# A change to a kernel

A Trainium2 kernel in raw Bass. Each change is traced through the code before it is run; then its result is given, and at the end why.

## The inputs

From the reference program:

~~~python
kernel_name = 'mk_decoder_postln_d2_seqx_r4_bc47c2'
~~~

The reference program's inputs, by name, type and shape:

~~~text
x: float32 [8, 100, 256]
ctx_1024: float32 [8, 361, 256]
mask_Bx1xSxS2_ik1: int32 [8, 1, 100, 361]
L0_attn_Wa_w: float32 [64, 256]
L0_attn_Wa_b: float32 [64]
L0_attn_B_w: float32 [64, 256]
L0_attn_C_w: float32 [256, 64]
L0_attn_D_w: float32 [256, 256]
L0_xattn_Wq: float32 [256, 256]
L0_xattn_bq: float32 [256]
L0_xattn_Wk: float32 [256, 256]
L0_xattn_bk: float32 [256]
L0_xattn_Wv: float32 [256, 256]
L0_xattn_bv: float32 [256]
L0_xattn_Wo: float32 [256, 256]
L0_xattn_bo: float32 [256]
L0_ffn_gate_w: float32 [8, 256]
L0_ffn_expert_w: float32 [8, 256, 256]
L0_ffn_expert_b: float32 [8, 256]
L0_ffn_combine_w: float32 [256, 256]
L1_attn_norm_w: float32 [4, 256]
L1_attn_W_in: float32 [4, 1024, 256]
L1_attn_conv_w: float32 [4, 512, 4]
L1_attn_conv_b: float32 [4, 512]
L1_attn_W_x: float32 [4, 96, 512]
L1_attn_W_dt: float32 [4, 512, 64]
L1_attn_b_dt: float32 [4, 512]
L1_attn_A_log: float32 [4, 512, 16]
L1_attn_D: float32 [4, 512]
L1_attn_W_out: float32 [4, 256, 512]
L1_xattn_Wq: float32 [256, 256]
L1_xattn_bq: float32 [256]
L1_xattn_Wk: float32 [256, 256]
L1_xattn_bk: float32 [256]
L1_xattn_Wv: float32 [256, 256]
L1_xattn_bv: float32 [256]
L1_xattn_Wo: float32 [256, 256]
L1_xattn_bo: float32 [256]
L1_ffn_clip_x: float32 [1]
L1_ffn_clip_down: float32 [1]
L1_ffn_w_gate: float32 [704, 256]
L1_ffn_w_up: float32 [704, 256]
L1_ffn_w_down: float32 [256, 704]
~~~

## The kernel

This version passes the check below. Parts that the changes do not touch are left out, as marked.

~~~python
from contextlib import ExitStack
import concourse.bass as bass
from concourse import mybir
ALU = mybir.AluOpType
ACT = mybir.ActivationFunctionType
F32 = mybir.dt.float32
BF16 = mybir.dt.bfloat16
I32 = mybir.dt.int32
AX = mybir.AxisListType
RMAX = bass.bass_isa.ReduceOp.max
B, S, D = 8, 100, 256
SK = 361
T = B * S
# ... lines 14 to 16 left out
H, DK = 16, 16
KC = 3
SKP = KC * P
E, TOP = 8, 2
NL = 4
DI = 512
CD = DI // P
RK, NS, DC = 64, 16, 4
G = 2
GB = B // G
GT = GB * S
I = 704
# ... lines 29 to 32 left out
CLIP_EPS = 1e-12
# ... lines 34 to 41 left out
QUAD = 4
QUADS = H // QUAD
# ... lines 44 to 47 left out
BX, HS = 3, 4
DVE_C = (0, 3, 4, 5, 7, 8, 10, 11, 13, 14, 15)
RESET = 1e30
SLOWEST = 1e-27
AT = {
# ... lines 53 to 59 stand in the diff
    "C": 4,
    "SM": 5,
    "O": 6,
    "N1": 6,
    "N1e": 8,
    "XT": 9,
    "LG": 10,
    "G": 11,
    "E": (10, 11, 12, 13),
    "M": (11, 12, 13, 14),
    "MT": 16,
    "CM": 17,
# ... lines 72 to 89 stand in the diff
    "gN": 4,
    "aH": 5,
    "pT": 7,
    "aT": 6,
    "pX": (9, 9, 8, 8, 15, 15, 16, 16),
# ... lines 95 to 124 left out
AHEAD = {
# ... lines 126 to 142 left out
def wait(eng, sem, value):
    if isinstance(value, int) and value <= 0:
        return
    eng.wait_ge(sem, value)
# ... lines 147 to 180 left out
        self.es = region.take(2 * QUAD, SKP)
        self.aT = region.take(2, QUAD * KC * S)
        self.cT = region.take(2, 4 * S)
# ... lines 184 to 190 left out
        self.mb = region.take(2, SK + 1, dtype=BF16)
        self.vm = region.take(2, SK)
def decoder(nc, inp, out):
    ctx = ExitStack()
    with ctx:
# ... lines 196 to 199 left out
        ps = ctx.enter_context(nc.psum_tensor("ps", [P, 8, 512], F32))
# ... lines 201 to 204 left out
        identb = sb("identb", [P, P], BF16)
# ... lines 206 to 216 left out
        arena = sb("arena", [P, WORDS])
# ... lines 218 to 310 left out
        hstat = sb("hstat", [P, 2, 5, QUAD])
        anyv = sb("anyv", [P, 4])
        astep, vstep = Steps(nc.scalar, act_steps), Steps(nc.vector, dve_steps)
        N_CONST = 17
# ... lines 315 to 320 stand in the diff
            return (k + 1,) if r == 0 and 0 <= k + 1 < B else ()
# ... lines 322 to 342 stand in the diff
            return 0 <= n < B * QUADS
        class Attn:
            def __init__(self, layer, rows):
                self.layer = layer
                self.steps = STEPS if layer == 0 else STEPS[H:]
                self.share = 1 if layer == 0 else 2
# ... lines 349 to 366 left out
                self.s_full = sem(n + "s_full")
                self.max_ready = sem(n + "max_ready")
                self.exp_ready = sem(n + "exp_ready")
                self.rs_ready = sem(n + "rs_ready")
                self.prob_ready = [sem(n + "prob_ready0"), sem(n + "prob_ready1")]
                self.av_full = sem(n + "av_full")
                self.cT_ready = sem(n + "cT_ready")
# ... lines 374 to 376 left out
                self.th_ready = sem(n + "th_ready")
                self.so_free = sem(n + "so_free")
                self.mask_ready = sem(n + "mask_ready")
# ... lines 380 to 386 stand in the diff
                        yield n // QUADS, f"T{n % QUADS}{i - 1}"
                    for b, c in keys_at(g, self.layer):
# ... lines 389 to 425 stand in the diff
                return RING + self.place[b, name] % 3
            def made(self, b, name):
                if (b, name) not in self.place:
                    return m_full
                return self.prod_full
            def wait_full(self, eng, b, name):
                if (b, name) not in self.place:
                    p_full(eng, ROUNDS - 1, "a" + name)
                else:
                    eng.wait_ge(self.prod_full, self.place[b, name] + 1)
            def wait_free(self, eng, b, name):
# ... lines 437 to 440 left out
                if self.layer == 1 and k in (1, 2):
                    out_read_wait(eng, ROUNDS - 1)
                wait(eng, self.prod_free[k % 3], k // 3)
# ... lines 444 to 452 left out
        attn = [Attn(0, front_rows), Attn(1, back_rows)]
# ... lines 454 to 479 left out
        def step(ins):
            vstep.mark(ins)
            vstep.settle()
# ... lines 483 to 486 left out
        def norm_start(par, z, whole=True, table=stat):
            V = nc.vector
            st = table[0:S, par]
# ... lines 490 to 497 left out
        def norm_root(pool, par, many=1, table=stat):
            G_ = nc.gpsimd
            st = table[0:S, par:par + many]
# ... lines 501 to 513 left out
        def norm_end(dve, par, z, dst, done, again=False):
            norms.ended += not again
            st = stat[0:S, par]
            dve.wait_ge(n_root, norms.ended)
            nc.vector.tensor_scalar(dst, z, st[:, 6:7], st[:, 9:10], ALU.subtract, ALU.mult).then_inc(done, 1)
# ... lines 519 to 525 left out
        def mm(outp, lhsT, rhs, first, last):
            return nc.tensor.matmul(outp, lhsT, rhs, start=first, stop=last)
        def pe_k(pe, a, b, par, c):
            if c == 0:
                half = 8 * (a.layer + 1)
                pe.wait_ge(a.ctx_in[par], half * b + half * (2 - par))
            n = f"K{c}"
            a.wait_free(pe, b, n)
            o = ps[:, a.bank(b, n), 0:SK]
            for k in range(KD):
                last = mm(o, wk[:, k, c * P:(c + 1) * P], a.ctxT[:, par, k], k == 0, k == KD - 1)
            last.then_inc(a.made(b, n), 1)
        def pe_v(pe, a, b, par, kc):
            n = f"V{kc}"
            a.wait_free(pe, b, n)
            o = ps[0:rows(kc), a.bank(b, n), 0:D]
            for k in range(KD):
                last = mm(o, a.ctxT[:, par, k, kc * P:kc * P + rows(kc)], wv[:, k, :], k == 0, k == KD - 1)
            last.then_inc(a.made(b, n), 1)
# ... lines 545 to 558 left out
        def pe_scores(pe, a, n):
            if a.layer == 0 and n == 0:
                pe.wait_ge(xt_ready, B)
            b, qd = divmod(n, QUADS)
            par = b % 2
            if qd == 0:
                for name in ("K1", "Q0", "Q1"):
                    a.wait_read(pe, b, name)
                if a.layer == 1:
                    pe.wait_ge(a.mask_ready, b + 1)
            if a.layer == 1 and n == 0:
                pe.wait_ge(m_scan, 2 * UNITS * ROUNDS)
                wait_c(pe, UNITS * ROUNDS - 1)
            wait(pe, a.exp_ready, n * QUAD)
# ... lines 573 to 582 stand in the diff
            a.wait_free(pe, b, name)
            for k in range(QUAD):
                i, kc = divmod(r * QUAD + k, KC)
                if k == 0 or kc == 0:
                    pe.wait_ge(a.prob_ready[i // 2], 2 * n + i % 2 + 1)
                last = nc.tensor.transpose(ps[:, a.bank(b, name), k * S:(k + 1) * S],
                                           a.es[0:S, (n * QUAD + i) % 8, kc * P:(kc + 1) * P], ident[0:S, 0:S])
            last.then_inc(a.prod_full, 1)
        def pe_values(pe, a, n):
            b, qd = divmod(n, QUADS)
            for r in range(KC):
                a.wait_read(pe, b, f"T{qd}{r}")
            if qd == 0:
                a.wait_read(pe, b, "V2")
                wait(pe, a.cT_ready, b)
            share = a.share
            for kc in range(KC):
                for i in range(QUAD):
                    last = mm(ps[32 * i:32 * i + 32, 4, qd // share * S:(qd // share + 1) * S],
                              a.vv[:, b % 2, kc * H + head_of(qd, i), :],
                              a.aT[:, n % 2, (i * KC + kc) * S:(i * KC + kc + 1) * S],
                              kc == 0 and qd % share == 0, kc == KC - 1 and qd % share == share - 1)
            last.then_inc(a.av_full, 1)
        def pe_sums(pe, a, b):
            pe.wait_ge(a.cT_ready, b + 1)
            a.wait_free(pe, b, "SM")
            mm(ps[:, a.bank(b, "SM"), 0:4 * S], spread, a.cT[:, b % 2], True, True).then_inc(a.prod_full, 1)
        def pe_o(pe, a, b, par):
            if a.layer == 0:
                a.wait_read(pe, b, "SM")
            else:
                pe.wait_ge(a.cT_ready, b + 1)
            a.wait_free(pe, b, "O")
# ... lines 616 to 626 left out
        def pe_logits(pe, a, b, par):
            a.wait_read(pe, b, "XT")
            a.wait_free(pe, b, "LG")
# ... lines 630 to 632 left out
        def pe_experts(pe, a, b, par, j):
# ... lines 634 to 640 left out
            mm(o, ones3[0:3, :], exb3[0:3, j * 2 * D:(j + 1) * 2 * D], False, True).then_inc(a.prod_full, 1)
        def pe_combine(pe, a, b, par):
            a.wait_read(pe, b, "MT")
            a.wait_free(pe, b, "CM")
            for k in range(KD):
                last = mm(ps[0:S, a.bank(b, "CM"), 0:D], mxT[:, par, k * S:(k + 1) * S], cmw[:, k, :], k == 0, k == KD - 1)
            last.then_inc(a.prod_full, 1)
        def pe_attn(pe, a, steps):
            for g in steps:
                n, i = divmod(g, QUAD)
# ... lines 651 to 667 stand in the diff
                        pm_turn(pe, 0)
                    for e in range(2 * CD):
                        if g == AHEAD["pX"][e]:
                            pm_in(pe, 0, e)
                    if g == AHEAD["pB"]:
                        pm_dbc(pe, 0)
                    for c in range(CD):
                        if g == AHEAD["pD"][c]:
# ... lines 676 to 680 left out
                    for b in fin(g, AT["XT"]):
                        pe.wait_ge(a.x_ready, b + 1)
                        pe_turn(pe, a, b, "XT", a.x2[0:S, b % 2])
                    for b in fin(g, AT["LG"]):
                        pe_logits(pe, a, b, b % 2)
                    for j in range(E // 2):
                        for b in fin(g, AT["E"][j]):
                            pe_experts(pe, a, b, b % 2, j)
                    for b in fin(g, AT["MT"]):
                        pe.wait_ge(a.so_free, 4 * (b + 1))
# ... lines 691 to 710 stand in the diff
            for k in range(KD):
                mm(ps[0:S, YBANK[b], 0:D], xT0[:, k, b * S:(b + 1) * S], dw_[:, k, :], k == 0, False)
        def pe_xt(pe, b):
# ... lines 714 to 716 left out
            elif b == 0:
# ... lines 718 to 721 left out
                                           ident[0:S, 0:S])
            last.then_inc(xt_full, 1)
        def act_k(act, a, b, par, c):
# ... lines 725 to 731 stand in the diff
            n, i = divmod(v, QUAD)
            act.wait_ge(a.max_ready, 2 * n + i // 2 + 1)
            nc.scalar.activation(a.es[0:S, v % 8, 0:SK], ps[0:S, i, 0:SK], ACT.Exp,
                                 bias=hstat[0:S, n % 2, 0, i:i + 1], scale=1.0,
                                 accum_out=hstat[0:S, n % 2, 1, i:i + 1]).then_inc(a.exp_ready, 1)
        def act_probs(act, a, n, r):
            b, qd = divmod(n, QUADS)
            name = f"T{qd}{r}"
            a.wait_full(act, b, name)
            wait(act, a.av_full, n - 1)
            nc.scalar.activation(a.aT[:, n % 2, r * QUAD * S:(r + 1) * QUAD * S], ps[:, a.bank(b, name), 0:QUAD * S],
                                 ACT.Copy).then_inc(a.freed(b, name), 1)
        def act_turn(act, a, b, name, dst, scale=1.0):
            a.wait_full(act, b, name)
            nc.scalar.activation(dst, ps[:, a.bank(b, name), 0:KD * S], ACT.Copy, scale=scale).then_inc(a.freed(b, name), 1)
        def act_attn(act, a, steps):
            for g in steps:
                n, i = divmod(g, QUAD)
                for b in fin(g, AT["C"]):
                    act.wait_ge(a.av_full, (b + 1) * QUADS)
                    w = QUADS // a.share * S
                    nc.scalar.activation(a.cT[:, b % 2, 0:w], ps[:, 4, 0:w], ACT.Copy).then_inc(a.cT_ready, 1)
# ... lines 754 to 759 left out
                if a.layer == 0:
# ... lines 761 to 789 left out
                    for b in fin(g, AT["LG"]):
                        st = stat[0:S, b % 2]
                        act.wait_ge(a.lg_ready, b + 1)
                        nc.scalar.activation(probs[0:S, b % 2], ps[0:S, a.bank(b, "LG"), 0:E], ACT.Exp,
                                             bias=st[:, 12:13], scale=1.0,
                                             accum_out=st[:, 13:14]).then_inc(a.freed(b, "LG"), 1)
                    for j in range(E // 2):
                        for b in fin(g, AT["E"][j]):
                            a.wait_full(act, b, f"E{j}")
                            wait(act, a.so_free, b * 4 + j - 1)
                            nc.scalar.activation(so[0:S, j % 2], ps[0:S, a.bank(b, f"E{j}"), :], ACT.Tanh,
                                                 scale=0.5).then_inc(a.th_ready, 1)
                    if g == AHEAD["aU"]:
# ... lines 803 to 833 stand in the diff
        def pool_attn(pool, a):
# ... lines 835 to 843 stand in the diff
                        nc.gpsimd.tensor_tensor(x_tok[:, b, :], x_tok[:, b, :], bob[:, :], ALU.add).then_inc(xo_ready, 1)
                    for at in ("N1", "N2"):
                        for b in fin(g, AT[at]):
                            norm_root(pool, b % 2)
                    if g == AHEAD["gN"]:
# ... lines 849 to 857 left out
                    if g == AHEAD["gB"][1]:
                        pool.wait_ge(a.so_free, 4 * B)
                        gm_bx(pool, 1)
                else:
                    for b in pre(g, AT["1x"]):
# ... lines 863 to 869 stand in the diff
            def cast(k, n):
                G_.tensor_scalar(exp3[:, k], exb, 1.0, 1.0, ALU.mult, ALU.mult).then_inc(a_bias, 1)
                pool.wait_ge(a_bias, n)
# ... lines 873 to 891 left out
        def dve_v(dve, a, b, par, kc):
# ... lines 893 to 895 left out
            if kc == 0:
                wait(dve, a.av_full, (b - 1) * QUADS)
# ... lines 898 to 904 left out
        def dve_q(dve, a, b, par):
            for c in range(KD):
                n = f"Q{c}"
# ... lines 908 to 911 left out
                    head_rows[:, :].rearrange("p (h o) -> p h o", o=1).to_broadcast([P, 2, S]), ALU.add,
                    ALU.mult).then_inc(a.freed(b, n), 1)
# ... lines 914 to 932 stand in the diff
            n, i = divmod(g, QUAD)
            if i == 0 and has_quad(n):
                dve_max(dve, a, n, 0)
            if i == 0 and has_quad(n - 1):
                dve_scale(dve, a, n - 1, 2, 2)
            if i == 0 and has_quad(n):
# ... lines 939 to 944 stand in the diff
            nc.vector.scalar_tensor_tensor(c, ps[:, a.bank(b, "SM"), 0:4 * S], 2.0, c, ALU.add,
                                           ALU.mult).then_inc(a.freed(b, "SM"), 1)
        def dve_gates(dve, a, b, par):
            st = stat[0:S, par]
            pr = probs[0:S, par]
            a.wait_read(dve, b, "LG")
            step(nc.vector.reciprocal(st[:, 14:15], st[:, 13:14]))
# ... lines 952 to 959 left out
            nc.vector.scalar_tensor_tensor(pr, st[:, 16:24], float(TOP), pr, ALU.is_lt, ALU.mult).then_inc(gates_ready, 1)
            dve.wait_ge(gates_ready, b + 1)
        def dve_mix(dve, a, b, par, j):
            m, pr = mx[0:S, par], probs[0:S, par]
            dve.wait_ge(a.th_ready, b * 4 + j + 1)
            nc.vector.scalar_tensor_tensor(so[0:S, j % 2], so[0:S, j % 2], 1.0, ps[0:S, a.bank(b, f"E{j}"), :],
                                           ALU.add, ALU.mult).then_inc(a.freed(b, f"E{j}"), 1)
            a.wait_read(dve, b, f"E{j}")
            for e in (2 * j, 2 * j + 1):
# ... lines 969 to 972 left out
                ins = nc.vector.scalar_tensor_tensor(m, src, pr[:, e:e + 1], m, ALU.mult, ALU.add)
# ... lines 974 to 978 left out
        def dve_resid(dve, a, b):
            z = a.zt[0:S, b % 2]
            a.wait_full(dve, b, "O")
            dve.wait_ge(xo2 if a.layer == 1 else xo_ready, b + 1)
            nc.vector.tensor_tensor(z, ps[0:S, a.bank(b, "O"), 0:D], x_tok[:, b, :],
                                    ALU.add).then_inc(a.freed(b, "O"), 1)
            a.wait_read(dve, b, "O")
            norm_start(b % 2, z)
        def query_rows(dve, a, b):
            t = a.x1[0:S, b % 2]
            p_read(dve, ROUNDS - G + b // GB, f"O{b % GB // 2}")
            if b >= 2:
                a.wait_read(dve, b - 2, "XT")
                dve.wait_ge(xo2, b - 1)
            step(nc.vector.tensor_tensor(t, x_tok[:, b, :], xm[:, b, :], ALU.add))
            norm_start(b % 2, t)
# ... lines 995 to 1003 stand in the diff
                if a.layer == 0:
                    for b in pre(g, AT["Qc"]):
                        dve_q(dve, a, b, b % 2)
                    for k in range(2):
                        if g == AHEAD["vC"][k]:
                            vm_conv_first(dve, 2 * k)
                    for b in fin(g, AT["SM"]):
# ... lines 1011 to 1015 left out
                    for b in fin(g, AT["LG"]):
                        a.wait_full(dve, b, "LG")
                        V.tensor_reduce(stat[0:S, b % 2, 12:13], ps[0:S, a.bank(b, "LG"), 0:E], AX.X, ALU.max,
                                        negate=True).then_inc(a.lg_ready, 1)
# ... lines 1020 to 1024 left out
                    for b in fin(g, AT["N2"]):
                        z = a.zt[0:S, b % 2]
                        a.wait_full(dve, b, "CM")
                        V.tensor_tensor(z, ps[0:S, a.bank(b, "CM"), 0:D], a.x2[0:S, b % 2],
                                        ALU.add).then_inc(a.freed(b, "CM"), 1)
                        a.wait_read(dve, b, "CM")
# ... lines 1031 to 1036 left out
                    for b in fin(g, AT["N2e"]):
                        norm_end(dve, b % 2, a.zt[0:S, b % 2], x_tok[:, b, :], a.y_ready)
                        dve.wait_ge(a.y_ready, b + 1)
                        V.tensor_copy(xm[:, b, :], x_tok[:, b, :]).then_inc(a.out_ready, 1)
                else:
                    for b in pre(g, AT["1x"]):
# ... lines 1043 to 1053 stand in the diff
                    if g == H * (B - 1) + 10:
# ... lines 1055 to 1061 stand in the diff
                        V.tensor_copy(x_tok[:, b, :], a.x2[0:S, b % 2]).then_inc(a.out_ready, 1)
        ld_w, ld_wo = sem("ld_w"), sem("ld_wo")
        m_rs, m_rstd, m_h = sem("m_rs"), sem("m_rstd"), sem("m_h")
# ... lines 1065 to 1076 left out
        ROUNDS = G * NL
# ... lines 1078 to 1092 left out
        def p_full(eng, m, n):
            if first(m, n):
                attn[0].wait_full(eng, 0, "m" + n)
            else:
                eng.wait_ge(m_full, place[m, n] + 1)
        def p_free(eng, m, n):
            if first(m, n):
                attn[0].wait_free(eng, 0, "m" + n)
            else:
                wait(eng, m_free[place[m, n] % 2], place[m, n] // 2)
        def p_read(eng, m, n):
            if first(m, n):
                attn[0].wait_read(eng, 0, "m" + n)
# ... lines 1106 to 1161 left out
        def mam_sync(sp):
# ... lines 1163 to 1165 left out
            attn[0].wait_full(sp, B - 1, "O")
            sp_rows_in(sp, 0, 0)
            sp.wait_ge(attn[0].out_ready, B)
# ... lines 1169 to 1181 left out
        def pm_turn(pe, m):
            pe.wait_ge(m_h, m + 1)
            for k in range(KD):
# ... lines 1185 to 1188 left out
                last.then_inc(p_made(m, f"T{k}"), 1)
# ... lines 1190 to 1216 left out
        def pm_dt(pe, m, c):
# ... lines 1218 to 1221 left out
            mm(ps[:, p_bank(m, n), 0:GT], w_dt[0:RK, c * P:(c + 1) * P], dbc[0:RK, :], True, True).then_inc(p_made(m, n), 1)
        def pm_reduce(pe, unit):
            m, u = divmod(unit, UNITS)
            c, nq = divmod(u, NQ)
            if nq == 0:
                wait(pe, m_y2, CD * m + c - 1)
# ... lines 1228 to 1235 left out
        def pm_out(pe, m, h):
            pe.wait_ge(ld_wo, 16 * (m // G + 1))
            pe.wait_ge(m_y2, CD * (m + 1))
            n = f"O{h}"
            p_free(pe, m, n)
            for b in (2 * h, 2 * h + 1):
                o = ps[0:S, p_bank(m, n), (b % 2) * D:(b % 2 + 1) * D]
                mm(o, ident[0:S, 0:S], xm[:, (m % G) * GB + b, :], True, False)
                for c in range(CD):
                    last = mm(o, y2[:, c, b * S:(b + 1) * S], w_out[:, c, :], False, c == CD - 1)
            last.then_inc(m_full, 1)
        def guest_pe(pe, u):
# ... lines 1248 to 1259 left out
            if u == LAST["pQ"]:
                a.wait_read(pe, 0, "XT")
# ... lines 1262 to 1269 left out
        def guest_pool(pool, u):
# ... lines 1271 to 1276 left out
            if u == LAST["gX"]:
                norm_root(pool, 0)
                pool.wait_ge(n_root, norms.rooted)
                st = stat[0:S, 0]
# ... lines 1281 to 1566 left out
        def gm_bx(pool, unit):
# ... lines 1568 to 1571 left out
            wait(pool, m_scan, 2 * (unit - BX + 1))
# ... lines 1573 to 1583 left out
        def mam_pool(pool):
            pool.wait_ge(attn[0].out_ready, B)
# ... lines 1586 to 1607 left out
        def vm_conv(dve, m, g, c0):
            dve.wait_ge(m_acc, 2 * m + CD)
            for s in range(1, DC):
                for c in (c0, c0 + 1):
# ... lines 1612 to 1615 left out
                    ins = nc.vector.scalar_tensor_tensor(a3, x3, cvw[:, k:k + 1], a3, ALU.mult, ALU.add)
# ... lines 1617 to 1622 left out
        def vm_conv_first(dve, c0):
            dve.wait_ge(m_acc, c0 + 2)
            for s in range(1, DC):
                for c in (c0, c0 + 1):
# ... lines 1627 to 1629 left out
                    ins = nc.vector.scalar_tensor_tensor(a3, x3, cvw[:, k:k + 1], a3, ALU.mult, ALU.add)
# ... lines 1631 to 1636 left out
        def vm_first(dve):
            attn[0].wait_read(dve, B - 1, "E3")
# ... lines 1639 to 1653 left out
        def vm_unit(dve, unit):
            wait(dve, m_red, unit - HS + 1)
# ... lines 1656 to 1666 left out
        def mam_dve(dve):
            dve.wait_ge(attn[0].out_ready, B)
# ... lines 1669 to 1688 left out
        def attn1_sync(sp):
            a = attn[1]
            sp.wait_ge(m_y2, CD * (ROUNDS - 1))
            for b in range(2):
                load_ctx(sp, a, b, b)
            sp.wait_ge(m_y2, CD * ROUNDS)
# ... lines 1695 to 1698 left out
            for b in range(B):
                sp.wait_ge(f_out, b + 1)
                sp.dma_start(out[b], fo[0:S, b % 4]).then_inc(f_stored[b % 4], 16)
# ... lines 1702 to 1711 stand in the diff
            nc.gpsimd.memset(a.es[0:S, :, SK:SKP], 0.0).then_inc(m_zero, 1)
            gp_residual(pool, a, 0)
            pool_attn(pool, a)
# ... lines 1715 to 1720 stand in the diff
            vstep.settle()
            vstep.mark(nc.vector.tensor_scalar(anyv[0:S, par:par + 1], anyv[0:S, 2 + par:3 + par], -1.0, 1.0,
                                               ALU.mult, ALU.add))
            nc.vector.tensor_scalar(a.mb[0:S, par, 0:SK], v, MASKED, None, ALU.mult).then_inc(a.mask_ready, 1)
            dve.wait_ge(a.mask_ready, b + 1)
        def attn1_dve(dve):
            a = attn[1]
# ... lines 1728 to 1765 left out
        def pe_peak(pe, k):
# ... lines 1767 to 1769 left out
            mm(ps[:, 7, P:P + 1], ones_row[:, :], top[:, k:k + 1], True, True).then_inc(f_amaxed, 1)
        def ffn_pe(pe):
            pe.wait_ge(attn[1].out_ready, B)
            attn[1].wait_read(pe, B - 1, "FT")
# ... lines 1774 to 1779 left out
            for n in range(FU):
# ... lines 1781 to 1783 left out
                wait(pe, f_sil, n - DEEP + 1)
                wait(pe, f_h, n - DEEP + 1)
# ... lines 1786 to 1800 left out
        def act_ffn_weights(act):
            for j in range(4):
                act.wait_ge(f_wt, j + 1)
                w = (wgT, wuT)[j // 2]
                nc.scalar.activation(w[:, j % 2], ps[:, j, :].bitcast(BF16)[:, 0:I], ACT.Copy).then_inc(f_wtc, 1)
            for half in range(2):
                act.wait_ge(f_wt, 5 + half)
                nc.scalar.activation(wdT[0:IP, 4 * half:4 * half + 4].rearrange("p c d -> p (c d)"),
                                     ps[0:IP, half, :].bitcast(BF16), ACT.Copy).then_inc(f_wtc, 1)
        def ffn_act(act):
# ... lines 1811 to 1813 left out
            for n in range(FU):
# ... lines 1815 to 1822 left out
                wait(act, f_h, n - DEEP + 1)
# ... lines 1824 to 1831 left out
            for b in range(B):
# ... lines 1833 to 1835 left out
                st = stat8[0:S, b]
                nc.scalar.activation(fo[0:S, b % 4], zpair[b // 2 % 3][:, b % 2], ACT.Identity, bias=st[:, 11:12],
                                     scale=st[:, 9:10]).then_inc(f_out, 1)
        def ffn_pool(pool):
# ... lines 1840 to 1845 left out
            for p in range(B // 2):
                norm_root(pool, 2 * p, 2, stat8)
                st = stat8[0:S, 2 * p:2 * p + 2]
# ... lines 1849 to 1854 left out
        def quantise_weight(dve, part):
            V = nc.vector
# ... lines 1857 to 1871 left out
            V.tensor_scalar(q[:, h], f[:, h], -ROUND, None, ALU.add).then_inc(f_wq, 1)
# ... lines 1873 to 1886 left out
        def ffn_dve(dve):
            V = nc.vector
            step(V.memset(amx_in, 0.0))
            step(V.memset(unround, -ROUND))
            V.tensor_reduce(amx_in[0:S, 0:1], axm[0:S, :], AX.X, ALU.max).then_inc(f_amax, 1)
            dve_peak(dve, 0)
            activation_scale(dve, 0, sx, rx)
            attn[1].wait_read(dve, B - 1, "FT")
            for g in range(G):
                x = xT5[:, :, g * GT:(g + 1) * GT]
                step(V.tensor_scalar(x, x, rx, ROUND, ALU.mult, ALU.add))
                V.tensor_scalar(x, x, ROUND + QMAX, ROUND - QMAX - 1, ALU.min, ALU.max).then_inc(f_xr, 1)
                if g == 0:
                    vstep.mark(V.tensor_scalar(su, su, sx[0:IP], None, ALU.mult))
                    V.tensor_scalar(sg, sg, sx[0:IP], None, ALU.mult).then_inc(f_sg, 1)
# ... lines 1902 to 1912 left out
            V.tensor_reduce(amx_in[0:IP, 1:2], hmx, AX.X, ALU.max).then_inc(f_amax, 1)
            dve_peak(dve, 1)
            activation_scale(dve, 1, shx, rhx)
            for n in range(FU):
                g, c = divmod(n, IC)
                h = hh[0:IP, c, g * GT:(g + 1) * GT]
                V.tensor_scalar(h, h, rhx[0:IP], ROUND, ALU.mult, ALU.add).then_inc(f_r1, 1)
# ... lines 1920 to 2134 left out
~~~

## The check

Each version is built for the chip and then run in the instruction-level simulator with its race detector on. The run must end, and the outputs must be finite and agree with the reference within bounds. A version can fail by a data race, a semaphore race, a deadlock, NaN or inf, wrong values, a read of memory that it has not written, or a refusal by the build. The simulator fills memory that was never written with NaN and refuses most reads of bytes that still belong to an earlier tile.

## Change 1, to the kernel above

~~~diff
--- before.py
+++ after.py
@@ -53,7 +53,7 @@
     "K": (0, 1),
     "K1": (6, 7),
     "V0": (2, 3, 4),
-    "V": ((8, 18, 19), (10, 13, 14)),
+    "V": (8, 18, 19),
     "Q": 9,
     "Qc": 9,
     "xo": 14,
@@ -72,18 +72,18 @@
     "N2": 17,
     "N2e": 20,
     "1k": (3, 5),
-    "1x": 2,
+    "1K": (0, 4),
+    "1V": (5, 10, 12),
+    "1m": 2,
+    "1x": 3,
     "1xe": 5,
-    "1XT": 7,
-    "1XTc": 7,
-    "1Q": 9,
-    "1Qc": 9,
-    "1O": 5,
-    "1N": 6,
-    "1Ne": 8,
-    "1A": 9,
-    "1FT": 11,
-    "1FTc": 11,
+    "1XT": 9,
+    "1Q": 14,
+    "1O": (8, 5),
+    "1N": (9, 6),
+    "1Ne": (13, 8),
+    "1A": (17, 9),
+    "1FT": (16, 11),
     "pO": 2,
     "aK": 2,
     "aQ": 4,
@@ -315,6 +315,7 @@
         N_ATTN, N_ATTN1, N_MOE = 8, 7 + 2 * QUAD, 3
         YBANK, YBEHIND = (4, 5, 0, 1, 4, 0, 1, 4), (None, None, None, None, 0, 2, 3, 4)
         STEPS = range(-H, H * (B + 1) + 6)
+        LAST_QUADS = range((B + 1) * QUADS + 1)
         EARLY, REST = STEPS[:5], STEPS[5:]
         def pre(g, at):
             k, r = divmod(g - at, H)
@@ -322,21 +323,34 @@
         def fin(g, at):
             k, r = divmod(g - at, H)
             return (k - 1,) if r == 0 and 0 <= k - 1 < B else ()
+        def ended(g, name):
+            yield from (b for b in fin(g, AT[name][0]) if b < B - 1)
+            yield from (b for b in fin(g, AT[name][1]) if b == B - 1)
         def keys_at(g, layer):
             for c in range(KD):
-                for b in pre(g, AT["K"][c]):
-                    if b != 1 or layer == 0:
+                if layer == 0:
+                    for b in pre(g, AT["K"][c]):
                         yield b, c
-                if layer == 1 and g == AT["K1"][c]:
+                    continue
+                for b in pre(g, AT["1K"][c]):
+                    if b > 1:
+                        yield b, c
+                if g == AT["K1"][c]:
                     yield 1, c
         def values_at(g, layer):
             for kc in range(KC):
+                if layer == 1:
+                    for b in pre(g, AT["1V"][kc]):
+                        yield b, kc
+                    continue
                 for b in pre(g, AT["V0"][kc]):
                     if b == 0:
                         yield b, kc
-                for b in pre(g, AT["V"][layer][kc]):
+                for b in pre(g, AT["V"][kc]):
                     if b > 0:
                         yield b, kc
+        def quad_steps(n):
+            return range(QUAD * n, QUAD * n + QUAD)
         def has_head(v):
             return 0 <= v < B * H
         def has_quad(n):
@@ -380,7 +394,25 @@
                 self.out_ready = sem(n + "out_ready")
                 self.place = {k: n for n, k in enumerate(self.order())}
             def order(self):
-                L0 = self.layer == 0
+                if self.layer == 1:
+                    for n in LAST_QUADS:
+                        for g in quad_steps(n):
+                            for b, c in keys_at(g, 1):
+                                yield b, f"K{c}"
+                            for b, kc in values_at(g, 1):
+                                yield b, f"V{kc}"
+                            for b in pre(g, AT["1XT"]):
+                                yield b, "XT"
+                            for b in pre(g, AT["1Q"]):
+                                yield from ((b, "Q0"), (b, "Q1"))
+                            for b in ended(g, "1O"):
+                                yield b, "O"
+                            for b in ended(g, "1FT"):
+                                yield b, "FT"
+                        if has_quad(n - 1):
+                            for r in range(KC):
+                                yield (n - 1) // QUADS, f"T{(n - 1) % QUADS}{r}"
+                    return
                 for g in self.steps:
                     n, i = divmod(g - QUAD, QUAD)
                     if i and has_quad(n):
@@ -389,37 +421,27 @@
                         yield b, f"K{c}"
                     for b, kc in values_at(g, self.layer):
                         yield b, f"V{kc}"
-                    if L0:
-                        for b in pre(g, AT["Q"]):
-                            yield from ((b, "Q0"), (b, "Q1"))
-                        if g == AHEAD["pT"]:
-                            yield from ((0, "mT0"), (0, "mT1"))
-                        for e in range(2 * CD):
-                            if g == AHEAD["pX"][e]:
-                                yield 0, f"mX{e}"
-                        if g == AHEAD["pB"]:
-                            yield 0, "mDB"
-                        for c in range(CD):
-                            if g == AHEAD["pD"][c]:
-                                yield 0, f"mD{c}"
-                        for name in ("SM", "O", "XT", "LG"):
-                            for b in fin(g, AT[name]):
-                                yield b, name
-                        for j in range(E // 2):
-                            for b in fin(g, AT["E"][j]):
-                                yield b, f"E{j}"
-                        for name in ("MT", "CM"):
-                            for b in fin(g, AT[name]):
-                                yield b, name
-                    else:
-                        for b in pre(g, AT["1XT"]):
-                            yield b, "XT"
-                        for b in pre(g, AT["1Q"]):
-                            yield from ((b, "Q0"), (b, "Q1"))
-                        for b in fin(g, AT["1O"]):
-                            yield b, "O"
-                        for b in fin(g, AT["1FT"]):
-                            yield b, "FT"
+                    for b in pre(g, AT["Q"]):
+                        yield from ((b, "Q0"), (b, "Q1"))
+                    if g == AHEAD["pT"]:
+                        yield from ((0, "mT0"), (0, "mT1"))
+                    for e in range(2 * CD):
+                        if g == AHEAD["pX"][e]:
+                            yield 0, f"mX{e}"
+                    if g == AHEAD["pB"]:
+                        yield 0, "mDB"
+                    for c in range(CD):
+                        if g == AHEAD["pD"][c]:
+                            yield 0, f"mD{c}"
+                    for name in ("SM", "O", "XT", "LG"):
+                        for b in fin(g, AT[name]):
+                            yield b, name
+                    for j in range(E // 2):
+                        for b in fin(g, AT["E"][j]):
+                            yield b, f"E{j}"
+                    for name in ("MT", "CM"):
+                        for b in fin(g, AT[name]):
+                            yield b, name
             def bank(self, b, name):
                 if (b, name) not in self.place:
                     return p_bank(ROUNDS - 1, "a" + name)
@@ -573,10 +595,13 @@
             for i in range(QUAD):
                 r = slice(32 * i, 32 * i + 32)
                 last = mm(ps[0:S, i, 0:SK], a.qm[r, par, qd], a.kT[r, par, qd // 2], True, a.layer == 0)
-            if a.layer == 1:
-                for i in range(QUAD):
-                    last = mm(ps[0:S, i, 0:SK], identb[0:S, 0:S], a.mb[0:S, par, 0:SK], False, True)
-            last.then_inc(a.s_full, 1)
+            if a.layer == 0:
+                last.then_inc(a.s_full, 1)
+                return
+            for i in range(QUAD):
+                last = mm(ps[0:S, i, 0:SK], identb[0:S, 0:S], a.mb[0:S, par, 0:SK], False, True)
+                if i % 2:
+                    last.then_inc(a.s_full, 1)
         def pe_probs(pe, a, n, r):
             b, qd = divmod(n, QUADS)
             name = f"T{qd}{r}"
@@ -651,17 +676,15 @@
                 if i == 0:
                     if has_quad(n):
                         pe_scores(pe, a, n)
-                    if a.layer == 1 and n < 2:
-                        pm_out(pe, ROUNDS - 1, n)
                     if has_quad(n - 2):
                         pe_values(pe, a, n - 2)
                 elif has_quad(n - 1):
                     pe_probs(pe, a, n - 1, i - 1)
                 for b, c in keys_at(g, a.layer):
                     pe_k(pe, a, b, b % 2, c)
-                for b, kc in values_at(g, a.layer):
+                for b, kc in values_at(g, 0):
                     pe_v(pe, a, b, b % 2, kc)
-                if a.layer == 0:
+                if True:
                     for b in pre(g, AT["Q"]):
                         pe_q(pe, a, b, b % 2)
                     if g == AHEAD["pT"]:
@@ -691,20 +714,35 @@
                         pe_turn(pe, a, b, "MT", mx[0:S, b % 2])
                     for b in fin(g, AT["CM"]):
                         pe_combine(pe, a, b, b % 2)
-                else:
+        def pe_attn_last(pe, a):
+            for n in LAST_QUADS:
+                if has_quad(n):
+                    pe_scores(pe, a, n)
+                if n < 2:
+                    pm_out(pe, ROUNDS - 1, n)
+                if has_quad(n - 2):
+                    pe_values(pe, a, n - 2)
+                for g in quad_steps(n):
+                    for b, c in keys_at(g, 1):
+                        pe_k(pe, a, b, b % 2, c)
+                    for b, kc in values_at(g, 1):
+                        pe_v(pe, a, b, b % 2, kc)
                     for b in pre(g, AT["1XT"]):
                         pe.wait_ge(a.in_ready, b + 1)
                         pe_turn(pe, a, b, "XT", a.x1[0:S, b % 2])
                     for b in pre(g, AT["1Q"]):
                         a.wait_read(pe, b, "XT")
                         pe_q(pe, a, b, b % 2)
-                    for b in fin(g, AT["1O"]):
+                    for b in ended(g, "1O"):
                         pe_o(pe, a, b, b % 2)
                     if g == H * B + 6:
                         pe_ffn_weights(pe)
-                    for b in fin(g, AT["1FT"]):
+                    for b in ended(g, "1FT"):
                         pe.wait_ge(a.x_ready, b + 1)
                         pe_turn(pe, a, b, "FT", a.x2[0:S, b % 2])
+                if has_quad(n - 1):
+                    for r in range(KC):
+                        pe_probs(pe, a, n - 1, r)
         def pe_direct(pe, b):
             if YBEHIND[b] is not None:
                 pe.wait_ge(z1_ready, YBEHIND[b] + 1)
@@ -725,7 +763,7 @@
             n = f"K{c}"
             a.wait_full(act, b, n)
             if c == 0:
-                wait(act, a.s_full, (b - 1) * QUADS)
+                wait(act, a.s_full, (b - 1) * QUADS * (a.layer + 1))
             nc.scalar.activation(a.kT[:, par, c], ps[:, a.bank(b, n), 0:SK], ACT.Identity,
                                  bias=bk[:, c:c + 1], scale=1.0).then_inc(a.freed(b, n), 1)
         def act_exp(act, a, v):
@@ -803,31 +841,46 @@
                         am_unit(act, 0)
                     for b in fin(g, AT["MT"]):
                         act_turn(act, a, b, "MT", mxT[:, b % 2], 0.5)
-                else:
+        def act_attn_last(act, a):
+            for n in LAST_QUADS:
+                for g in quad_steps(n):
+                    if has_head(g):
+                        act_exp(act, a, g)
+                for g in quad_steps(n):
+                    for b in fin(g, AT["C"]):
+                        act.wait_ge(a.av_full, (b + 1) * QUADS)
+                        w = QUADS // a.share * S
+                        nc.scalar.activation(a.cT[:, b % 2, 0:w], ps[:, 4, 0:w], ACT.Copy).then_inc(a.cT_ready, 1)
                     for h in range(2):
                         if g == AT["1k"][h]:
                             am_keep(act, ROUNDS - 1, 1, h)
-                    for b in pre(g, AT["1XTc"]):
+                    for b, c in keys_at(g, 1):
+                        act_k(act, a, b, b % 2, c)
+                    for b in pre(g, AT["1XT"]):
                         act_turn(act, a, b, "XT", a.x2T[:, b % 2])
                     if g == H * B + 8:
                         act_ffn_weights(act)
-                    for b in fin(g, AT["1FTc"]):
+                    for b in ended(g, "1FT"):
                         a.wait_full(act, b, "FT")
                         nc.scalar.activation(xT5[:, :, b * S:(b + 1) * S],
                                              ps[:, a.bank(b, "FT"), 0:KD * S].rearrange("p (k t) -> p k t", k=KD),
                                              ACT.Copy).then_inc(a.freed(b, "FT"), 1)
+                if has_quad(n - 1):
+                    for r in range(KC):
+                        act_probs(act, a, n - 1, r)
         def act_xt(act, b):
             act.wait_ge(xt_full, b + 1)
             nc.scalar.activation(qT_in[:, :, b * S:(b + 1) * S],
                                  ps[:, 2 + b % 2, 0:KD * S].rearrange("p (k t) -> p k t", k=KD),
                                  ACT.Copy).then_inc(xt_ready, 1)
-        def pool_scale(pool, a, n, i, k):
-            pool.wait_ge(a.rs_ready, 2 * n + i // 2 + 1)
-            for j in range(i, i + k):
+        def pool_scale(pool, a, n):
+            pool.wait_ge(a.rs_ready, n + 1)
+            bp = n // QUADS % 2
+            for j in range(QUAD):
                 e = a.es[0:S, (n * QUAD + j) % 8, 0:SK]
                 rs = hstat[0:S, n % 2, 2, j:j + 1]
                 ready = a.prob_ready[j // 2]
-                nc.gpsimd.tensor_scalar(e, e, rs, 1.0, ALU.mult, ALU.mult).then_inc(ready, 1)
+                nc.gpsimd.tensor_scalar(e, e, rs, anyv[0:S, bp:bp + 1], ALU.mult, ALU.mult).then_inc(ready, 1)
         def gp_residual(pool, a, b):
             pool.wait_ge(a.in_ready, b + 1)
             nc.gpsimd.tensor_tensor(x_tok[:, b, :], a.x1[0:S, b % 2], bob[:, :], ALU.add).then_inc(xo2, 1)
@@ -835,9 +888,7 @@
             for g in a.steps:
                 n, i = divmod(g, QUAD)
                 if a.layer == 1 and i == 0 and has_quad(n - 1):
-                    pool_scale(pool, a, n - 1, 2, 2)
-                if a.layer == 1 and i == 2 and has_quad(n):
-                    pool_scale(pool, a, n, 0, 2)
+                    pool_scale(pool, a, n - 1)
                 if a.layer == 0:
                     for b in pre(g, AT["xo"]):
                         pool.wait_ge(xt_full, b + 1)
@@ -863,7 +914,7 @@
                         norm_root(pool, b % 2)
                     for b in pre(g, AT["1xe"]):
                         gp_residual(pool, a, b)
-                    for b in fin(g, AT["1N"]):
+                    for b in ended(g, "1N"):
                         norm_root(pool, b % 2)
         def pool_bias_parts(pool):
             G_ = nc.gpsimd
@@ -914,19 +965,17 @@
         def dve_scale(dve, a, n, i, k):
             dve.wait_ge(a.exp_ready, n * QUAD + i + k)
             st = hstat[0:S, n % 2]
-            if a.layer == 0:
-                step(nc.vector.reciprocal(st[:, 2, i:i + k], st[:, 1, i:i + k]))
-                for j in range(i, i + k):
-                    e = a.es[0:S, (n * QUAD + j) % 8, 0:SK]
-                    nc.vector.tensor_scalar(e, e, st[:, 2, j:j + 1], CLIP_EPS, ALU.mult,
-                                            ALU.max).then_inc(a.prob_ready[j // 2], 1)
-            else:
-                step(nc.vector.reciprocal(st[:, 3, i:i + k], st[:, 1, i:i + k]))
-                bp = n // QUADS % 2
-                nc.vector.tensor_scalar(st[:, 2, i:i + k], st[:, 3, i:i + k], anyv[0:S, bp:bp + 1], None,
-                                        ALU.mult).then_inc(a.rs_ready, 1)
+            step(nc.vector.reciprocal(st[:, 2, i:i + k], st[:, 1, i:i + k]))
+            for j in range(i, i + k):
+                e = a.es[0:S, (n * QUAD + j) % 8, 0:SK]
+                nc.vector.tensor_scalar(e, e, st[:, 2, j:j + 1], CLIP_EPS, ALU.mult,
+                                        ALU.max).then_inc(a.prob_ready[j // 2], 1)
+        def dve_sums_last(dve, a, n):
+            dve.wait_ge(a.exp_ready, n * QUAD + QUAD)
+            st = hstat[0:S, n % 2]
+            nc.vector.reciprocal(st[:, 2, 0:QUAD], st[:, 1, 0:QUAD]).then_inc(a.rs_ready, 1)
         def dve_max(dve, a, n, i):
-            dve.wait_ge(a.s_full, n + 1)
+            dve.wait_ge(a.s_full, n + 1 if a.layer == 0 else 2 * n + i // 2 + 1)
             nc.vector.tensor_reduce(hstat[0:S, n % 2, 0, i:i + 2], ps[0:S, i:i + 2, 0:SK], AX.X, ALU.max,
                                     negate=True).then_inc(a.max_ready, 1)
         def dve_quad(dve, a, g):
@@ -939,6 +988,12 @@
                 dve_max(dve, a, n, 2)
             if i == 2 and has_quad(n):
                 dve_scale(dve, a, n, 0, 2)
+        def dve_quad_last(dve, a, n):
+            if has_quad(n - 1):
+                dve_sums_last(dve, a, n - 1)
+            if has_quad(n):
+                dve_max(dve, a, n, 0)
+                dve_max(dve, a, n, 2)
         def dve_sums(dve, a, b):
             a.wait_full(dve, b, "SM")
             c = a.cT[:, b % 2]
@@ -995,9 +1050,12 @@
         def dve_attn(dve, a, steps):
             V = nc.vector
             for g in steps:
-                dve_quad(dve, a, g)
+                if a.layer == 0:
+                    dve_quad(dve, a, g)
+                elif g % QUAD == 0:
+                    dve_quad_last(dve, a, g // QUAD)
                 if a.layer == 1:
-                    for b in pre(g, 2):
+                    for b in pre(g, AT["1m"]):
                         dve_mask(dve, a, b, b % 2)
                 for b, kc in values_at(g, a.layer):
                     dve_v(dve, a, b, b % 2, kc)
@@ -1043,11 +1101,11 @@
                         query_rows(dve, a, b)
                     for b in pre(g, AT["1xe"]):
                         norm_end(dve, b % 2, a.x1[0:S, b % 2], a.x1[0:S, b % 2], a.in_ready)
-                    for b in fin(g, AT["1N"]):
+                    for b in ended(g, "1N"):
                         dve_resid(dve, a, b)
-                    for b in fin(g, AT["1Ne"]):
+                    for b in ended(g, "1Ne"):
                         norm_end(dve, b % 2, a.zt[0:S, b % 2], a.x2[0:S, b % 2], a.x_ready)
-                    for b in pre(g, AT["1Qc"]):
+                    for b in pre(g, AT["1Q"]):
                         dve_q(dve, a, b, b % 2)
                     if g >= H + 3 and (g - H - 3) % 8 == 0 and (g - H - 3) // 8 < 9:
                         quantise_weight(dve, (g - H - 3) // 8)
@@ -1055,7 +1113,7 @@
                         step(V.memset(onesf[:, :], 1.0))
                         vstep.mark(V.tensor_scalar(dgs[:, 0], ident[:, :], sd[:, 0:1], None, ALU.mult))
                         V.tensor_scalar(dgs[:, 1], ident[:, :], sd[:, 1:2], None, ALU.mult).then_inc(f_diag, 1)
-                    for b in fin(g, AT["1A"]):
+                    for b in ended(g, "1A"):
                         dve.wait_ge(a.x_ready, b + 1)
                         vstep.mark(V.tensor_reduce(axm[0:S, b:b + 1], a.x2[0:S, b % 2], AX.X, ALU.max,
                                                    apply_absolute_value=True))
@@ -1702,10 +1760,9 @@
             for k in range(4):
                 sp.wait_ge(f_stored[k], 16 * B // 4)
         def attn1_pe(pe):
-            a = attn[1]
-            pe_attn(pe, a, a.steps)
+            pe_attn_last(pe, attn[1])
         def attn1_act(act):
-            act_attn(act, attn[1], attn[1].steps)
+            act_attn_last(act, attn[1])
         def attn1_pool(pool):
             a = attn[1]
             pool.wait_ge(m_bx, UNITS * ROUNDS)
@@ -1715,6 +1772,9 @@
         def dve_mask(dve, a, b, par):
             dve.wait_ge(a.ctx_in[par], 16 * b + 16 * (2 - par))
             v = a.vm[0:S, par]
+            if b >= 2:
+                for ready in a.prob_ready:
+                    dve.wait_ge(ready, 2 * QUADS * (b - 1))
             vstep.mark(nc.vector.tensor_scalar(v, a.mk[0:S, par], 0.0, None, ALU.is_equal))
             vstep.settle()
             vstep.mark(nc.vector.tensor_reduce(anyv[0:S, 2 + par:3 + par], v, AX.X, ALU.min))
~~~

### Trace

1. Diff inventory, in order:
- `AT`: layer-1 times move; `V` becomes flat; new `1K`, `1V`, `1m`; `1O/1N/1Ne/1A/1FT` become pairs.
- `LAST_QUADS` = range(37), `ended`, `keys_at`, `values_at`, `quad_steps`.
- `order()`: a new layer-1 sequence for the three-bank ring (`prod_full`, `prod_free`).
- `pe_scores`: layer 1 increments `s_full` twice per quad.
- `pe_attn` keeps layer 0; `pe_attn_last` is new.
- `act_k`: the `s_full` threshold is scaled. `act_attn_last` is new.
- `pool_scale`: a whole quad, `anyv` as second scalar, `rs_ready` once per quad.
- DVE: `dve_sums_last`, the `dve_max` threshold, `dve_quad_last`, moved steps.
- `dve_mask`: new waits on `prob_ready`.

2. Does `order()` match PE issue? PE per quad n: scores, `pm_out` for n<2, values(n-2), then per step K, V, XT, Q, O, FT, then `pe_probs(n-1)` r=0..2. `order()` yields K, V, XT, Q0, Q1, O, FT, then T0..T2 of n-1. First trip, n=0: K at g=0 gives b=1, dropped by `if b > 1`; nothing is yielded. n=1: g=5 V0 of b=1 (place 0), g=6 K0 (1), g=7 K1 (2), then T00..T02 (3,4,5). Last: n=33 g=133 O of b=7; n=34 g=139 FT of b=7, inside 0..147. For b=6, FT falls at g=128. The lists agree.

3. First ring uses. Places 1 and 2 call `out_read_wait(eng, ROUNDS - 1)`. The visible reader candidate is `am_keep` at g=3 and g=5; ACT reaches g=5 before its `act_k` at g=6, and PE issued `pm_out(1)` before both, so no cycle shows. Bank RING (place 0) has no such wait; PE had passed `m_scan`, `wait_c`, `m_y2 >= CD * (m + 1)`, and at scores(1) `exp_ready >= 4`. The bodies of `out_read_wait` and `p_bank` are left out.

4. `s_full`. All four score matmuls, then mask matmuls i=0..3, incrementing at i=1 and i=3. `dve_max` waits 2n+1 for banks 0-1 and 2n+2 for banks 2-3. Matmuls complete in program order, by the Trainium skill's TensorE page, so at 2n+1 banks 0-1 are final and PE writes only 2-3: no shared bank. The next scores wait `exp_ready >= 4n`, and each exp followed its max. Layer 0 retains one increment and n+1.

5. `kT` reuse. `act_k` for b=2 waits (2-1)*4*2=8 = quads 0..3 of b=0. For b=7 it waits 48, quads 0..23, issued well before PE quad 24 at g=96. Both match. Could `dve_q`, whose waits are left out, be weakened by the doubled count? At g=16(b-1)+14 DVE has already run `dve_max` for quad 4b-1, hence `s_full >= 8b`, which covers every reader of `qm` for b-2.

6. Exponentials, sums, scaling. DVE quad n: `exp_ready >= 4n` then reciprocal of quad n-1, `rs_ready` = n; Pool waits (n-1)+1 = n. `hstat[..,2]` of parity n is rewritten only after exps(n), which follow scores(n), which follow `pe_probs(n-2)`, which waited on both `prob_ready` semaphores up to 2(n-2)+2. Thus Pool had finished reading. The same chain protects `es` slot reuse and `hstat[..,1]`; `hstat[..,0]` is protected by the `exp_ready` wait in the scores.

7. New Pool operand. `tensor_scalar(e, e, rs, anyv[...], mult, mult)`: two [S,1] fp32 SBUF scalars, no PSUM. Who writes `anyv`? The marked `tensor_scalar` in `dve_mask`, followed by the DVE op that raises `mask_ready`, on which DVE then waits, before a later reciprocal raises `rs_ready`. VectorE's queue is strict FIFO, and the `dgs` pair under `f_diag` uses this covering form. Arithmetic remains e * rs * any.

8. Is `anyv` overwritten early? The mask for b comes at quad 4(b-1). Both `prob_ready` semaphores receive two increments per quad; quads through 4b-5 give 8(b-1) = `2 * QUADS * (b - 1)`. For b=2: 8, quads 0..3. Pool scales quad 4b-5 at the first step of quad 4(b-1), after DVE raised `rs_ready` in `dve_quad_last`, which precedes the mask at r=2. The wait closes the overwrite and cannot block itself; at b=7 it is 48 with Pool at quad 23.

9. Values and aT. ACT `act_probs(n-1)` waits `av_full >= n-2`; PE issued values(n-3) at quad n-1. PE values(n-2) wait for T reads done at ACT's quad n-1. `C` for b at quad 4b+5 waits 4(b+1), met by values(4b+3) at the start of that PE quad; the next batch's first values, PE quad 4b+6, wait `cT_ready`. For `vv`, V0 of b at quad 4b-3 needs `av_full >= 4(b-1)`, i.e. values(4b-5), already issued there. V2 at quad 4b-1 precedes values(4b) at 4b+2.

10. Ring cycles across engines, middle window w:
- quad 4w: K0, FT, T's, all ACT, consumed in the same order.
- 4w+1: K1 (ACT), V0 (DVE at r=5, before its `1xe` work), T's.
- 4w+2: O at r=8 (DVE r=9), XT at r=9 (ACT), V1 at r=10 (DVE).
- 4w+3: V2, Q0, Q1 (DVE), then T's.

ACT runs the four exps first, needing only scores(n) and `dve_max(n)`, both at the front of their quads. No consumer waits on a product later in PE order before freeing an older one. XT needs `in_ready` from r=5; Q at r=14 needs ACT's XT.

11. Norms. Window w has query b=w+1 at 3 to 5 and residual b=w-1 at 9 to 13, the same `stat` parity, not overlapping. Pool's roots follow order 3, 9. Last window: 6 then 8, with no query. `x2` of b is reread by FT at r=16 and on DVE at r=17; its next write, b+2, follows O of b+2, later on PE. The b=7 copy at g=137 follows `norm_end` at 136, and FT at 139 waits `x_ready`.

12. FFN weights. PE at g=134, ACT at g=136. ACT's `C` at 132 needs values(31), issued at PE quad 33's start; nothing else ACT waits for lies between. PE's T reads for quad 31 imply all exps read banks 0-3.

13. Context loads: the waits of `load_ctx` reuse are left out. K still precedes V2 (r=12) within each b, so V2 remains the final context read for every b.

14. Weighing: no fault follows from printed lines. The riskiest access is Pool's read of `anyv`, closed by `dve.wait_ge(ready, 2 * QUADS * (b - 1))` and by `rs_ready`. Remaining risk is in left-out waits (`out_read_wait`, SP loads, the guest code). The forecast is a pass.

Verdict before the run: it passes the check (chance of passing: 80 in 100).

### Result

The version failed with a data race.

~~~text
RaceCondition: Single-core race (core 0)
READ(arena) without proper synchronization with prior op WRITE(arena) that updates a1_ctx_in1 to 16, but this READ only waited on a1_ctx_in1 >= 0. The prior op is SDMA packets on HWDGE queue of SP (qSPDynamicHW) engines 0,1,2,3,4,5,6,7,8,9,10,11,12,13,14,15 (#143 on engine 0).
Prior Instruction I-287 :  SP DMACopy out=[dt.float32@arena_set+39638:[[45400, 128], [1, 722]]] in=[dt.float32@in_ctxT_set+92416:[[722, 128], [1, 722]]] queue=qSPDynamicHW mode=Copy oob_is_err=True cce_op=AluOpType.bypass single_packet=False ant_dge_precooked=True  update:S[a1_ctx_in1]+=16
Current Instruction I-3811 :  PE Matmult out=[dt.float32@ps_set+2560:[[4096, 128], [1, 256]]] in=[dt.float32@wv_set:[[512, 128], [1, 256]], dt.float32@arena_set+39638:[[45400, 128], [1, 128]]] start_tensor_calc=True stop_tensor_calc=False tile_size=(128, 128) tile_position=(0, 0) 
~~~

## Trying a fix

The message sets a `wv` matmul on PE (I-3811), with its output at `ps_set+2560`, which is 5 * 512 (bank 5), against SP's load of `ctxT` (I-287), which raises `a1_ctx_in1` to 16. PE had waited only for 0. This is `pe_v` of layer 1, b=1. Only `pe_k` with `c == 0` waits on `ctx_in`; `pe_v` relied on coming later. The new `"1V": (5, 10, 12)` puts V0 of b=1 at g=5, while `"K1": (6, 7)` still puts its K0 at g=6. For b > 1, K0 at remainder 0 comes first. A repair must put the wait before V0: 16 * 1 + 16 * (2 - 1) = 32. Placing it in `pe_v` leaves `order()` and the ring as they are; moving `K1` earlier would reorder them.

~~~diff
--- before.py
+++ after.py
@@ -559,4 +559,6 @@
             last.then_inc(a.made(b, n), 1)
         def pe_v(pe, a, b, par, kc):
+            if a.layer == 1 and kc == 0:
+                pe.wait_ge(a.ctx_in[par], 16 * b + 16 * (2 - par))
             n = f"V{kc}"
             a.wait_free(pe, b, n)
~~~

V0 now waits for the same count as K0 of its batch, so V0, V1 and V2 all follow the load. The load of b=1 is issued after an earlier round's `m_y2`, and needs nothing from this quad, so no cycle arises. For other batches the wait repeats one already met. The remaining risk is a second fault behind the first: earlier writes of `vv`, or the left-out `out_read_wait` and load reuse. A pass is more likely than not. Chance of passing: 72 in 100.

The patched version passed the check.

The run confirms that V0 of b=1 lacked its wait; the patched version was not run on a chip. The patch cures the fault and keeps the whole change. Where K0 comes first, the wait is redundant. "Only `pe_k` with `c == 0` waits on `ctx_in`" holds, in the printed lines, for PE alone: `dve_mask` waits on it too. For b=0, "already met" rests on left-out lines. So does the claim that the load of b=1 "needs nothing from this quad", because the body of `load_ctx` is left out. `"K1": (4, 5)` is another place, untested.

## Why change 1 failed

The deciding rule is in the Trainium skill's DMA page: only a semaphore's full completion count shows that the data has landed. Before the change, V0 of b=1 came at g=10, behind K0's wait at g=6 in PE's order. The wait in `dve_mask` at g=2 did not stand in for it: `exp_ready >= 4` follows maxima that DVE issued before that mask. Nothing else in the printed lines orders this read after the load, so a chip could read bytes from before the load landed.

The trace in hindsight. Step 2 wrote down the deciding order, "g=5 V0 of b=1 (place 0), g=6 K0 (1)", but tested only that `order()` matches PE issue. Step 3 took V0 as the first ring use and checked its bank, not its operand `a.ctxT`. Step 13 checked the other end of the buffer's life: "K still precedes V2" bears on when a context may be overwritten, not on when it may first be read.

No step asked whether K0 precedes V0 on PE for every b. It does for b > 1, where `1K` starts at r=0, and step 10 traced such a middle window. Comparing `pe_k`, whose `if c == 0` carries the wait, with the body of `pe_v`, whose one wait was `a.wait_free`, shows the missing order.

Step 14's "no fault follows from printed lines" was thus false: the fault lay in printed lines, not in the left-out waits that it named as the remaining risk.

To carry over. When a change retimes work that shares a DMA-loaded buffer, find the wait that covers the load and check, for every batch and above all the specially scheduled ones, that each reader still comes after it on its engine, waits for the load itself, or is ordered after it through another engine that waited.
